# A change to a kernel

A Trainium2 kernel in raw Bass. Each change is traced through the code before it is run; then its result is given, and at the end why.

## The inputs

From the reference program:

~~~python
kernel_name = 'mk_gnn_resnorm_d4_gnn_r16_9bc49c'
~~~

The reference program's inputs, by name, type and shape:

~~~text
x: float32 [3125, 128]
src: int32 [50000]
dst: int32 [50000]
edge_attr_128: float32 [50000, 128]
edge_weight: float32 [50000]
L0_gnn_W1: float32 [128, 128]
L0_gnn_b1: float32 [128]
L0_gnn_W2: float32 [128, 128]
L0_gnn_b2: float32 [128]
L0_gnn_W3: float32 [128, 128]
L0_gnn_b3: float32 [128]
L1_gnn_weight_l: float32 [128, 128]
L1_gnn_weight_r: float32 [128, 128]
L1_gnn_att: float32 [1, 4, 32]
L1_gnn_bias: float32 [128]
L2_gnn_W_f: float32 [384, 128]
L2_gnn_b_f: float32 [128]
L2_gnn_W_s: float32 [384, 128]
L2_gnn_b_s: float32 [128]
L3_gnn_conv_W: float32 [10, 128, 128]
L3_gnn_conv_b: float32 [10, 128]
L3_gnn_ln_g: float32 [10, 128]
L3_gnn_ln_b: float32 [10, 128]
L3_gnn_res_W: float32 [128, 128]
L3_gnn_res_b: float32 [128]
L3_gnn_res_g: float32 [128]
L3_gnn_res_beta: float32 [128]
~~~

## The kernel

This version passes the check below. Parts that the changes do not touch are left out, as marked.

~~~python
import numpy as np
import concourse.bass as bass
from concourse import mybir
F32 = mybir.dt.float32
I32 = mybir.dt.int32
BF16 = mybir.dt.bfloat16
ALU = mybir.AluOpType
ACT = mybir.ActivationFunctionType
AX = mybir.AxisListType
N = 3125
E = 50000
D = 128
T = 125
NS = N // T
G = 6
NG = -(-N // G)
EB = 512
PARTS = 3
# ... lines 19 to 32 left out
class Semaphores:
    def __init__(self, nc):
        self.nc, self.taken, self.c, self.stages = nc, [], {}, 0
    def take(self, name):
        self.taken.append(self.nc.alloc_semaphore(name))
        return self.taken[-1]
# ... lines 39 to 57 left out
def constants(nc, c):
    s_c = c["sems"].take("constants_step")
# ... lines 60 to 70 left out
            o.link(nc.gpsimd.tensor_copy(c["ramp"][:, :], ramp_i))
# ... lines 72 to 80 left out
BW = 450
# ... lines 82 to 91 left out
def edge_lanes(nc, c, d, x_src, x_dst, x_w, x, columns):
    from contextlib import ExitStack
    with ExitStack() as ctx:
        def sb(name, shape, dt=F32):
            return ctx.enter_context(nc.sbuf_tensor(name, shape, dt))
# ... lines 97 to 150 left out
         s_lt, s_tab, s_p, s_lx, s_xt, s_xc) = (c["sems"].take("lanes_" + n) for n in names)
        s_row = [c["sems"].take(f"search_row_gathered_{k}") for k in range(GC)]
        s_gl = [c["sems"].take(f"lanes_gathered_{k}") for k in range(GC)]
        s_fix = c["sems"].take("lanes_made_local")
# ... lines 155 to 176 left out
        def _(pool):
# ... lines 178 to 212 left out
            for k in range(GC):
                pool.indirect_dma_start(lanes[:, k, 0:EL, :].rearrange("p e w -> p (e w)"), None, d["edges"][:, :],
                                        bass.IndirectOffsetOnAxis(ap=start_i[:, k:k + 1], axis=0)).then_inc(s_gl[k], 16)
# ... lines 216 to 225 left out
                t = nc.tensor.transpose(p_t[:, s // 4 % GC, s % 4, 0:T], xn[:, s, :], c["ident"][0:T, 0:T])
# ... lines 227 to 246 left out
                    m = nc.tensor.transpose(p_t[:, k, w, :], lanes[:, k, :, w], c["ident"][:, :])
                m.then_inc(s_lt, 1)
        @block.vector
        def _(dve):
# ... lines 251 to 304 left out
                i = vec.tensor_scalar(begun[:, k, :], c["ramp"][:, 0:UO], base[:, k:k + 1], None, ALU.is_ge)
# ... lines 306 to 308 left out
            for k in range(GC):
                dve.wait_ge(s_gl[k], 16)
                vec.tensor_scalar(lanes[:, k, 0:EL, 1], lanes[:, k, 0:EL, 1], own[:, 1, k:k + 1], None, ALU.subtract).then_inc(s_fix, 1)
def build_adjacency(nc, c, d, stage, ly):
    from contextlib import ExitStack
    with ExitStack() as ctx:
        def sb(name, shape, dt=F32):
            return ctx.enter_context(nc.sbuf_tensor(name, shape, dt))
# ... lines 317 to 341 left out
        (s_p, s_oh, s_mm, s_ev, s_om, s_oo, s_omm, s_oc, s_od, s_blk, s_loc, s_dg, s_xs, s_xp, s_xl, s_xv,
         s_af, s_ao, s_d, s_v, s_in, s_rt, s_n, s_t, s_c) = (c["sems"].take("build_" + n) for n in names)
# ... lines 344 to 354 left out
        def _(pool):
# ... lines 356 to 358 left out
            g.memset(more[:, :], -BIG).then_inc(s_p, 1)
            pool.wait_ge(s_p, 1)
            g.memset(xohr[:, T:T + 1], 1.0)
            g.memset(ohr[:, :, :, T:T + 1], 1.0).then_inc(s_p, 1)
            pool.wait_ge(s_p, 2)
            pool.sem_inc(s_oo, 1)
            for b in range(NSP):
                lo, hi = bounds(pool, b)
                with pool.Fori(lo, hi) as i:
                    wait_alone(pool, c, s_om, (i + 1) * 32)
                    wait_alone(pool, c, s_omm, i + 1)
                    g.tensor_tensor(local[:, :], more[:, 1:2], first_cell[:, :], ALU.subtract).then_inc(s_loc, 1)
                    g.tensor_scalar(xohr[:, 0:T], c["ramp"][:, 0:T], more[:, 0:1], None, ALU.is_equal)
                    wait_alone(pool, c, s_loc, i + 1)
                    g.tensor_scalar(xcell[:, :], c["ramp"][:, 0:CELLS], local[:, 0:1], more[:, 2:3], ALU.is_equal, ALU.mult).then_inc(s_oo, 1)
        @block.vector
        def _(dve):
            vec = nc.vector
            dve.wait_ge(s_p, 2)
# ... lines 378 to 389 left out
            for n, (b, j, u) in enumerate(units):
# ... lines 391 to 394 left out
                    vec.tensor_tensor(ohr[:, k, 0:m, 0:T], c["ramp"][:, 0:T].unsqueeze(1).to_broadcast([128, m, T]),
                                      tab[:, 0, g0:g0 + m].unsqueeze(2).to_broadcast([128, m, T]), ALU.is_equal)
                for q, g in enumerate(u):
                    i = vec.tensor_scalar(cell[:, k, q, :], c["ramp"][:, 0:CELLS], tab[:, 1, g:g + 1], tab[:, 2, g:g + 1], ALU.is_equal, ALU.mult)
                i.then_inc(s_oh, 1)
                if n == PLACED_AT:
# ... lines 401 to 403 left out
                    vec.tensor_scalar(steps[:, :], c["ramp"][0:1, 0:UO], float(EL), float(EL), ALU.mult, ALU.add).then_inc(s_xv, 1)
# ... lines 405 to 426 left out
        def _(pe):
            pe.wait_ge(s_p, 2)
# ... lines 429 to 465 left out
            nc.tensor.transpose(p_r, c["dinv_n"][:, :], c["ident"][0:T, 0:T]).then_inc(s_t, 1)
        @block.scalar
        def _(act):
# ... lines 469 to 480 left out
            def extras(b):
                lo, hi = bounds(act, b)
                with act.Fori(lo, hi) as i:
                    wait_alone(act, c, s_omm, i + 2)
                    wait_alone(act, c, s_od, i + 1)
                    nc.scalar.copy(xsum[:, :], xacc[:, 0:CELLS]).then_inc(s_oc, 1)
# ... lines 487 to 505 left out
            nc.scalar.copy(c["dinv_rows"][:, :], p_r).then_inc(s_c, 1)
            act.wait_ge(s_c, 1)
            act.dma_start(d["dinv"].rearrange("(s r) -> s r", r=T), c["dinv_rows"][:, :]).then_inc(c["dinv_stored"], 16)
        @block.sync
        def _(sp):
            ly.begin(sp, d)
            for b in range(NSP):
                lo, hi = bounds(sp, b)
                with sp.Fori(lo, hi) as i:
                    e0 = sp.value_load(c["extra_first"][0:1, bass.ds(i, 1)], min_val=0, max_val=E)
                    wait_alone(sp, c, s_oo, i + 1)
                    sp.dma_start(more[0:EL, :], d["edges"][bass.ds(e0, EL), :]).then_inc(s_om, 16)
                    sp.dma_start(first_cell[:, :], c["extra_cells"][:, bass.ds(i, 1)]).then_inc(s_om, 16)
                sp.wait_ge(s_blk, b + 1)
                first = ORDER[b] * BW
                sp.dma_start(c["degree_parts"][0:NS, first:first + BW], stage[T:T + 1, slot[b], :, :]).then_inc(s_dg, 16)
                sp.dma_start(d["adj"][ORDER[b]], stage[:, slot[b], :, :]).then_inc(s_st[slot[b]], 16)
            sp.wait_ge(s_dg, NSP * 16)
def shared_tensors(nc):
    def sb(name, shape, dt=F32):
        return nc.alloc_sbuf_tensor(name, shape, dt)
    return {
        "sems": Semaphores(nc),
        "ramp": sb("ramp", [128, 640]),
# ... lines 530 to 545 left out
    def sb(name, shape, dt=F32):
        return stack.enter_context(nc.sbuf_tensor(name, shape, dt))
# ... lines 548 to 554 left out
PQ = 4
# ... lines 556 to 561 left out
class EdgePath:
    def __init__(self, nc, c, d, ctx, x_src, x_dst, room):
        sb, pb = scope(nc, ctx)
# ... lines 565 to 572 left out
        self.after = sb("pairs_up_to_tile", [NS - 1, 1])
        self.unit, self.shift = (room[:, NS * D + k * KP:NS * D + (k + 1) * KP] for k in range(2))
        self.passed = room[0:NS - 1, NS * D + 2 * KP:NS * D + 3 * KP]
        self.work = sb("path_work", [128, 16 * 128])
# ... lines 577 to 587 left out
        (self.s_ls, self.s_ld, self.s_pad, self.s_rm, self.s_p, self.s_v, self.s_bl, self.s_cn, self.s_ps, self.s_gr, self.s_pk, self.s_sf, self.s_pr,
         self.s_pd, self.s_dl, self.s_tr, self.s_tc, self.s_st, self.s_sh, self.s_nb, self.s_bm, self.s_bt, self.s_bs, self.s_ba, self.s_bc, self.s_pt) = (
            c["sems"].take("path_" + n) for n in names)
# ... lines 591 to 661 left out
                    m = nc.tensor.transpose(turned[:, w, a, :], self.differs[:, w, a * KC:(a + 1) * KC], c["ident"][:, :])
# ... lines 663 to 668 left out
                    m = nc.tensor.matmul(turned[0:1, w, a, 0:KC], self.breaks[:, 2 + w, a, e:e + 1], c["ident"][0:KC, 0:KC], start=True, stop=True)
            m.then_inc(self.s_pt, 1)
    def vector(self, dve, n):
# ... lines 672 to 681 left out
        if n == 2:
            dve.wait_ge(self.s_cn, 1)
            self.o.link(vec.scalar_tensor_tensor(self.after[:, :], c["lane"][0:NS - 1, 0:1], 1.0, ps[0:NS - 1, 0, 0:1], ALU.add, ALU.add))
            vec.tensor_scalar(self.passed[:, :], c["ramp"][0:NS - 1, 0:KP], self.after[:, 0:1], None, ALU.is_ge).then_inc(self.s_ps, 1)
        if n == 4:
            dve.wait_ge(self.s_gr, 1)
            self.o.link(vec.tensor_tensor(self.unit[:, :], c["ramp"][:, 0:KP], ps[:, 1, 0:KP], ALU.subtract))
# ... lines 689 to 695 left out
        if n == 6:
            dve.wait_ge(self.s_pd, 1)
            vec.tensor_tensor(c["pair_dst"][:, :], ps[:, 2, 0:KP], self.shift[:, :], ALU.subtract).then_inc(self.s_dl, 1)
# ... lines 699 to 719 left out
READY = [[s for s in range(NS) if k < (s + 1) * T <= k + n] for k, n in SPANS]
WIDE = max(len(r) for r in READY)
# ... lines 722 to 726 left out
class Layers:
    def __init__(self, nc, c, ctx, tag, weights, vectors, norm, ring=None):
        sb, _ = scope(nc, ctx)
        self.c, self.tag, self.norm, self.weights, self.vectors = c, tag, norm, weights, vectors
        self.held = 0 if ring is None else HELD
        self.L = L = len(weights)
        self.nv = len(vectors)
        self.w = sb(tag + "_weights", [128, L, D])
        self.rows = sb(tag + "_vector_rows", [self.nv * L, D])
# ... lines 736 to 741 left out
    def take_weights(self):
        self.s_w = self.c["sems"].take(self.tag + "_weights_loaded")
    def take(self):
        self.s_a = [self.c["sems"].take(f"{self.tag}_adjacency_loaded_{k}") for k in range(2)]
    def make_ring(self, nc, ctx):
        sb, _ = scope(nc, ctx)
        self.ring = sb(self.tag + "_adjacency", [128, 2, NS, BW])
        self.take()
        self.s_first = [self.c["sems"].take(f"{self.tag}_first_adjacency_loaded_{k}") for k in range(FIRST_PARTS)]
# ... lines 751 to 753 left out
    def load_layer(self, eng, l):
        eng.dma_start(self.w[:, l, :], self.weights[l]).then_inc(self.s_w, 16)
        for r, v in enumerate(self.vectors):
            eng.dma_start(self.rows[r * self.L + l:r * self.L + l + 1, :], v[l].unsqueeze(0)).then_inc(self.s_w, 16)
# ... lines 758 to 771 left out
class NormTail:
    def __init__(self, nc, c, ctx, tag, other, work):
        sb, _ = scope(nc, ctx)
# ... lines 775 to 778 left out
        (self.s_t, self.s_c, self.s_sq, self.s_vr, self.s_ln, self.s_dv, self.s_o, self.s_e) = (c["sems"].take(f"{tag}_{n}") for n in (
# ... lines 780 to 782 left out
    def tensor_center(self, pe, j):
# ... lines 784 to 787 left out
        self.nc.tensor.matmul(self.center[:, 0:n], self.c["center_w"][:, :], self.t[:, j % 2, 0:n], start=True, stop=True).then_inc(self.s_c, 1)
# ... lines 789 to 792 left out
    def scalar(self, act, j):
# ... lines 794 to 797 left out
        act.wait_ge(self.s_c, j + 1)
# ... lines 799 to 812 left out
class NormHead:
    def __init__(self, nc, c, tag):
        self.nc, self.c = nc, c
        (self.s_t, self.s_c, self.s_sq, self.s_vr, self.s_ln, self.s_dv, self.s_o) = (c["sems"].take(f"{tag}_{n}") for n in (
# ... lines 817 to 819 left out
    def tensor_center(self, pe, j):
# ... lines 821 to 824 left out
        self.nc.tensor.matmul(self.center[j % 2][:, 0:n], self.c["center_w"][:, :], self.t[:, j % 2, 0:n], start=True, stop=True).then_inc(self.s_c, 1)
# ... lines 826 to 831 left out
    def scalar_squares(self, act, j):
        n = SPANS[j][1]
        act.wait_ge(self.s_c, j + 1)
# ... lines 835 to 843 left out
    def vector_sum(self, dve, j):
        c0, n = SPANS[j]
        if j >= 2:
            dve.wait_ge(self.s_c, j - 1)
# ... lines 848 to 852 left out
class NodesNorm:
    def __init__(self, nc, c, ctx, other, out):
        sb, _ = scope(nc, ctx)
        self.nc, self.c, self.other, self.out = nc, c, other, out
        self.t = sb("norm_work", [128, 2, BW])
        self.rows = sb("out_nodes", [T, 2, WIDE, D])
        self.sq = sb("out_squares", [T, WIDE, D])
        self.total = sb("out_feature_sum", [T, 2, WIDE])
        self.spread = sb("out_square_sum", [T, 2, WIDE])
        self.scale = sb("out_deviation", [T, 2, WIDE])
        (self.s_t, self.s_tt, self.s_m, self.s_c, self.s_sq, self.s_v, self.s_ln, self.s_dv, self.s_o) = (c["sems"].take(f"out_{n}") for n in (
            "sum_ready", "tiles_turned", "features_summed", "tiles_centred", "squares_ready", "squares_summed", "log_ready", "deviation_ready", "tiles_scaled"))
        self.s_st = [c["sems"].take(f"out_stored_{k}") for k in range(2)]
# ... lines 866 to 869 left out
    def tiles(self, j):
        k = len(READY[j])
        return self.rows[:, j % 2, 0:k, :], self.turned[j % 2][0:T, 0:k * D].rearrange("r (s f) -> r s f", f=D), k
    def tensor(self, pe, j):
        pe.wait_ge(self.s_t, j + 1)
        if j >= 2:
            pe.wait_ge(self.s_c, j - 1)
        for k, s in enumerate(READY[j]):
            i = self.nc.tensor.transpose(self.turned[j % 2][0:T, k * D:(k + 1) * D], self.c["x_t"][:, s * T:(s + 1) * T], self.c["ident"][:, :])
        i.then_inc(self.s_tt, 1)
    def scalar(self, act, j):
        rows, _, k = self.tiles(j)
        act.wait_ge(self.s_c, j + 1)
        if j >= 1:
            act.wait_ge(self.s_v, j)
        self.nc.scalar.activation(self.sq[:, 0:k, :], rows, ACT.Square).then_inc(self.s_sq, 1)
# ... lines 886 to 894 left out
    def vector(self, dve, j):
        rows, turned, k = self.tiles(j)
        vec = self.nc.vector
        dve.wait_ge(self.s_tt, j + 1)
        vec.tensor_reduce(self.total[:, j % 2, 0:k], turned, AX.X, ALU.add).then_inc(self.s_m, 1)
        dve.wait_ge(self.s_m, j + 1)
        if j >= 2:
            dve.wait_ge(self.s_st[j % 2], j // 2 * 16)
        vec.scalar_tensor_tensor(rows, self.total[:, j % 2, 0:k].unsqueeze(2).to_broadcast([T, k, D]), -1.0 / D, turned, ALU.mult, ALU.add).then_inc(self.s_c, 1)
# ... lines 904 to 907 left out
        dve.wait_ge(self.s_dv, j + 1)
        vec.tensor_tensor(rows, rows, self.scale[:, j % 2, 0:k].unsqueeze(2).to_broadcast([T, k, D]), ALU.mult).then_inc(self.s_o, 1)
    def store(self, sp, j):
        s0, k = READY[j][0], len(READY[j])
        sp.wait_ge(self.s_o, j + 1)
        sp.dma_start(self.out[s0 * T:(s0 + k) * T, :].rearrange("(s r) f -> r s f", r=T), self.rows[:, j % 2, 0:k, :]).then_inc(self.s_st[j % 2], 16)
    def stored(self, sp):
        for k in range(2):
            sp.wait_ge(self.s_st[k], 16 * len(range(k, NSP, 2)))
class TablesTail:
    def __init__(self, nc, c, d, ctx, norm, weights, rows, room, path):
# ... lines 919 to 929 stand in the diff
    def load(self, eng):
        for k, w in enumerate(self.weights):
            eng.dma_start(self.w[:, k * D:(k + 1) * D], w).then_inc(self.s_w, 16)
    def tensor(self, pe, j):
# ... lines 934 to 940 stand in the diff
                i = self.nc.tensor.matmul(ps[:, k, :], self.c["x_t"][:, s * T:(s + 1) * T], self.w[:, t * D:(t + 1) * D], start=True, stop=True)
            i.then_inc(self.s_m, 1)
# ... lines 943 to 962 stand in the diff
        sp.dma_start(self.table[s0 * T:(s0 + n) * T, :].rearrange("(s r) f -> r s f", r=T), self.out[:, j % 2, 0:n, :]).then_inc(self.s_st[j % 2], 16)
    def stored(self, sp):
        for k in range(2):
            sp.wait_ge(self.s_st[k], 16 * len(range(k, NSP, 2)))
class Residual:
    FROM, EVERY = 8, 3
    def __init__(self, nc, c, ctx, l):
        sb, pb = scope(nc, ctx)
        self.nc, self.c, self.l = nc, c, l
        self.sum = sb("identity_branch", [128, N])
        self.sq = sb("identity_squares", [128, BW])
        self.normed = sb("identity_normed", [128, BW])
        self.ps = pb("identity_psum", [128, 512])
        (self.s_y, self.s_sq, self.s_vr, self.s_ln, self.s_dv, self.s_nm, self.s_o, self.s_x) = (c["sems"].take("identity_" + n) for n in (
            "multiplied", "squares_ready", "variance_ready", "log_ready", "deviation_ready", "normed", "out", "added"))
    def use(self, w, vecs, eps, variance, L, nv):
        self.w, self.eps, self.variance = w, eps, variance
        self.row = [vecs[:, r * L + self.l:r * L + self.l + 1] for r in range(nv)]
# ... lines 981 to 1030 left out
def gcn_layers(nc, c, d, ly, tail, path=None, branch=None, nodes=None, tables=None, head=None):
    from contextlib import ExitStack
    L, tag, norm, w, ring, nv = ly.L, ly.tag, ly.norm, ly.w, ly.ring, ly.nv
    depth = L if branch is None else L - 1
    with ExitStack() as ctx:
        sb, pb = scope(nc, ctx)
        CM, BIAS = BW, 64
        vecs = sb(tag + "_vectors", [128, nv * L])
# ... lines 1039 to 1041 left out
        hp = pb(tag + "_node_psum", [128, 2, WIDE, D])
        op = pb(tag + "_out_psum", [128, 2, 512])
        vp = pb(tag + "_vector_psum", [128, 512])
        if norm:
            yb = sb(tag + "_normed", [128, CM])
            wm = sb(tag + "_weight_means", [128, 2, L])
# ... lines 1048 to 1051 left out
        (s_hm, s_hs, s_bs, s_br, s_cs, s_vt, s_bm, s_vec, s_sq, s_vr, s_dv, s_nm, s_ln, s_out, s_e) = (
            c["sems"].take(f"{tag}_{n}") for n in names)
# ... lines 1054 to 1056 left out
        if branch is not None:
            branch.use(w, vecs, eps, mp[:, 0, :], L, nv)
            nodes.use((vp, branch.ps), eps)
            head.use(nodes.t, (branch.sq, branch.normed), (branch.ps, op[:, 1, :]), (mp[:, 0, :], mp[:, 1, :]), eps)
        else:
            tail.use(path.ps[:, 0, :], path.ps[:, 1, :])
# ... lines 1063 to 1084 left out
        def _(pool):
            if path is not None:
                path.pool(pool)
# ... lines 1088 to 1090 left out
        def _(pe):
            if head is None:
                pe.wait_ge(ly.s_w, ly.loads)
# ... lines 1094 to 1096 left out
            nc.tensor.transpose(vp[:, 0:nv * L], ly.rows[:, :], c["ident"][0:nv * L, 0:nv * L]).then_inc(s_vt, 1)
            if norm:
                head.tensor_variance(pe, 0)
                pe.wait_ge(s_cs, 4)
                nc.tensor.matmul(vp[:, BIAS:BIAS + L], c["mean_w"][:, :], vecs[:, 0:L], start=True, stop=True).then_inc(s_bm, 1)
# ... lines 1102 to 1173 left out
        def _(act):
            if path is not None:
                path.loads(act)
# ... lines 1177 to 1187 left out
            for n, (l, b, c0, cols) in enumerate(blocks):
                row = [vecs[:, r * L + l:r * L + l + 1] for r in range(nv)]
                yk = y[:, n % 2, 0:cols]
                if not norm:
                    act.wait_ge(s_br, n + 1)
                    nc.scalar.activation(c["h_t"][:, c0:c0 + cols], yk, ACT.Relu, bias=row[0]).then_inc(s_out, 1)
                    path.stores(act, n)
# ... lines 1195 to 1216 left out
        def _(dve):
            vec = nc.vector
            vec.memset(eps[:, :], EPS).then_inc(s_e, 1)
            if head is None:
                dve.wait_ge(ly.s_w, ly.loads)
# ... lines 1222 to 1224 left out
            if norm:
# ... lines 1226 to 1229 left out
                vec.tensor_tensor(w[:, :, :], w[:, :, :], wm[:, 1, :].unsqueeze(2).to_broadcast([128, L, D]), ALU.subtract).then_inc(s_cs, 1)
                dve.wait_ge(s_vt, 1)
                vec.tensor_copy(vecs[:, :], vp[:, 0:nv * L]).then_inc(s_cs, 1)
            else:
                dve.wait_ge(s_vt, 1)
                vec.tensor_copy(vecs[:, :], vp[:, 0:nv * L]).then_inc(s_vec, 1)
            def scale(l, b):
                m = l * NSP + b
                s0, k = READY[b][0], len(READY[b])
                dve.wait_ge(s_hm, m + 1)
                vec.tensor_tensor(h[l % 2][:, s0:s0 + k, :], hp[0:T, m % 2, 0:k, :],
                                  c["dinv_n"][:, s0:s0 + k].unsqueeze(2).to_broadcast([T, k, D]), ALU.mult).then_inc(s_hs, 1)
            for b in range(NSP):
                if head is not None:
                    if b == 0:
# ... lines 1245 to 1247 left out
                        vec.tensor_tensor(vecs[:, 0:L], vecs[:, 0:L], vp[:, BIAS:BIAS + L], ALU.subtract).then_inc(s_vec, 1)
# ... lines 1249 to 1256 left out
            for n, (l, b, c0, cols) in enumerate(blocks):
# ... lines 1258 to 1264 left out
                if path is not None:
                    path.vector(dve, n)
# ... lines 1267 to 1294 left out
def attention(nc, c, d, att, rows, acc, meanwhile):
    from contextlib import ExitStack
    with ExitStack() as ctx:
        sb, pb = scope(nc, ctx)
        HW = HF + 1
        SW = HEADS * HW
        L = PQ * 128
        NL = HEADS * SB
        att_c = sb("att_column", [128, 1])
        att_bd = sb("att_by_head", [128, HEADS])
        first = sb("superblock_first_node", [T, NSB])
        others = sb("superblock_other_nodes", [T, NSB])
        breaks = sb("lane_breaks", [NL, 3, 4, 128], BF16)
# ... lines 1308 to 1314 stand in the diff
        u = sb("score_terms", [128, 3, L])
        select = sb("att_by_lane", [128, SB * (NL + 1)])
        up = sb("max_so_far", [NL, 128])
        lane_top = sb("lane_segment_max", [NL, 128])
        ends = sb("lane_end_max", [1, 2, HEADS, SB + 1])
        NE = HEADS * (SB + 1)
        run = sb("max_along_lanes", [1, 2, 2 * NE + 4])
        beside = sb("max_beside_lane_row", [1, 2, NL])
        side = sb("max_beside_lane", [NL, 2])
        half = sb("segment_max_left", [NL, 128])
# ... lines 1325 to 1332 left out
        p_z = pb("score_terms_psum", [128, 2, 512])
# ... lines 1334 to 1342 left out
        (s_in, s_p, s_ps, s_at, s_fs, s_fr, s_cl, s_oht, s_far, s_oh, s_z, s_lo, s_u, s_s, s_up, s_lt, s_r, s_rc, s_rn, s_bd,
         s_fl, s_dp, s_c, s_cc, s_hf, s_tp, s_d, s_k, s_kk, s_sl, s_x, s_w, s_wc, s_msg, s_A, s_rs, s_O) = (c["sems"].take("att_" + n) for n in names)
        s_g = [c["sems"].take(f"att_sources_gathered_{k}") for k in range(HOLD)]
        s_dr = [c["sems"].take(f"att_node_rows_loaded_{k}") for k in range(4)]
        s_bk = [c["sems"].take(f"att_breaks_loaded_{k}") for k in range(3)]
# ... lines 1348 to 1352 left out
        def _(pool):
            o = Order(pool, s_p)
# ... lines 1355 to 1361 left out
            for b in range(NPB):
                if b >= HOLD:
                    pool.wait_ge(s_msg, b - HOLD + 1)
                for q in range(PQ):
                    pool.indirect_dma_start(xj[:, b % HOLD, q, :], None, d["h_r"],
                                            bass.IndirectOffsetOnAxis(ap=c["pair_src"][:, b * PQ + q:b * PQ + q + 1], axis=0)).then_inc(s_g[b % HOLD], 16)
# ... lines 1368 to 1370 left out
        def _(sp):
            with nc.allow_non_contiguous_dma(reason="one value to a partition"):
                sp.dma_start(att_c[:, :], att.rearrange("o h f -> (h f) o")).then_inc(s_in, 16)
            for b in range(NPB):
# ... lines 1375 to 1385 left out
                sp.dma_start(dr[:, k, :], d["pair_dst"][b * PQ:(b + 1) * PQ, :].rearrange("k e -> (k e)").unsqueeze(0).to_broadcast([T, L])
                             ).then_inc(s_dr[k], 16)
            for b in range(NPB - 4, NPB):
                sp.wait_ge(s_dr[b % 4], 16 * (b // 4 + 1))
            for s in range(NSB - 3, NSB):
                sp.wait_ge(s_bk[s % 3], 16 * HEADS * (s // 3 + 1))
        @block.tensor
        def _(pe):
            def terms(b):
                tile = four(nc, pe, c["pair_tile"], b, NS - 1)
                pe.wait_ge(s_oht, b + 1)
                pe.wait_ge(s_g[b % HOLD], 16 * PQ * (b // HOLD + 1))
                if b >= 2:
                    pe.wait_ge(s_u, b - 1)
# ... lines 1400 to 1408 stand in the diff
                pe.wait_ge(s_u, b + 1)
                if s >= 2:
                    pe.wait_ge(s_d, s - 1)
                for q in range(PQ):
                    j = b % PER_SB * PQ + q
                    m = nc.tensor.matmul(p_s[0:NL, s % 2, 0:128], select[:, j * NL:(j + 1) * NL], u[:, b % 3, q * 128:(q + 1) * 128], start=j == 0, stop=j == SB - 1)
                m.then_inc(s_s, 1)
            def turn_ends(s):
                pe.wait_ge(s_lt, s + 1)
                if s >= 1:
                    pe.wait_ge(s_sl, s)
                nc.tensor.matmul(p_r[:, 0:NL], lane_top[:, 127:128], c["ident"][0:NL, 0:NL], start=True, stop=True)
                nc.tensor.matmul(p_r[:, NL:2 * NL], lane_top[:, 0:1], c["ident"][0:NL, 0:NL], start=True, stop=True).then_inc(s_r, 1)
            def turn_sides(s):
                pe.wait_ge(s_bd, s + 1)
                nc.tensor.matmul(p_c[:, 0:1], beside[0:1, 0, :], c["ones"][0:1, 0:1], start=True, stop=True)
                nc.tensor.matmul(p_c[:, 1:2], beside[0:1, 1, :], c["ones"][0:1, 0:1], start=True, stop=True
                                 ).then_inc(s_c, 1)
            def weights(s):
# ... lines 1428 to 1433 left out
                nc.tensor.transpose(p_w[:, 0:NL], wt[:, :], c["ident"][0:NL, 0:NL]).then_inc(s_w, 1)
# ... lines 1435 to 1460 left out
        def _(act):
            nc.scalar.preload_act_table_set(LOG_EXP)
            def copy_weights(b):
                act.wait_ge(s_w, b // PER_SB + 1)
# ... lines 1465 to 1467 left out
                nc.scalar.copy(msg[:, b % 2, :, :, HF:HW].rearrange("p q h o -> p q (h o)"), p_w[:, 0:NL].rearrange("p (h j) -> p j h", h=HEADS)[:, r:r + PQ, :]
                               ).then_inc(s_wc, 1)
            def onehots(b):
                if b >= 1:
                    act.wait_ge(s_oh, b)
                for q in range(PQ):
                    k = b * PQ + q
                    i = nc.scalar.activation(far[:, q, :], c["ramp"][:, 0:T], ACT.Abs, bias=c["pair_dst"][:, k:k + 1], scale=-1.0)
# ... lines 1476 to 1480 left out
            def sloped(b):
# ... lines 1482 to 1484 left out
                nc.scalar.activation(low[:, b % 2, :], p_z[:, b % 2, :], ACT.Copy, scale=SLOPE).then_inc(s_lo, 1)
            def copy_ends(s):
                act.wait_ge(s_r, s + 1)
                if s >= 1:
                    act.wait_ge(s_dp, s)
                    nc.scalar.copy(ends[:, 0, :, 0:1], run[:, (s - 1) % 2, 0:NE].rearrange("o (h j) -> o h j", h=HEADS)[:, :, SB:SB + 1])
                nc.scalar.copy(ends[:, 0, :, 1:SB + 1], p_r[:, 0:NL].rearrange("o (h j) -> o h j", h=HEADS))
                nc.scalar.copy(ends[:, 1, :, 0:SB], p_r[:, NL:2 * NL].rearrange("o (h j) -> o h j", h=HEADS)).then_inc(s_rc, 1)
# ... lines 1493 to 1497 left out
            def exponents(s):
                act.wait_ge(s_d, s + 1)
                if s >= 1:
                    act.wait_ge(s_w, s)
                nc.scalar.activation(wt[:, :], df[:, :], ACT.Exp).then_inc(s_x, 1)
            nc.scalar.activation(acc[:, :, :, :].rearrange("r w s f -> r (w s f)"), c["ramp"][0:T, 0:1].to_broadcast([T, 2 * NS * SW]), ACT.Copy, scale=0.0
# ... lines 1504 to 1519 left out
        def _(dve):
# ... lines 1521 to 1532 left out
            dve.wait_ge(s_p, 3)
# ... lines 1534 to 1536 left out
            def onehots_t(b):
# ... lines 1538 to 1540 left out
                vec.tensor_scalar(oht[:, b % 2, :], dr[:, b % 4, :], c["lane"][0:T, 0:1], None, ALU.is_equal).then_inc(s_oht, 1)
            def leaky(b):
# ... lines 1543 to 1545 left out
                vec.tensor_tensor(u[:, b % 3, :], low[:, b % 2, :], p_z[:, b % 2, :], ALU.max).then_inc(s_u, 1)
# ... lines 1547 to 1554 left out
            def along_lanes(s):
# ... lines 1556 to 1564 left out
                if s >= 1:
                    dve.wait_ge(s_c, s)
# ... lines 1567 to 1570 left out
                vec.tensor_tensor(fall[:, :], ends[:, 0, :, 0], back.rearrange("o (h j) -> o h j", h=HEADS)[:, :, 0], ALU.subtract).then_inc(s_fl, 1)
                dve.wait_ge(s_fl, s + 1)
                vec.tensor_scalar(drop[:, :], fall[:, :], 0.0, None, ALU.min).then_inc(s_dp, 1)
            def maxima(s):
                dve.wait_ge(s_c, s + 1)
# ... lines 1576 to 1583 left out
                vec.tensor_tensor(df[:, :], p_s[0:NL, s % 2, 0:128], top[:, :], ALU.subtract).then_inc(s_d, 1)
# ... lines 1585 to 1629 left out
class Bridge:
    def __init__(self, nc, c, ctx):
        sb, _ = scope(nc, ctx)
# ... lines 1633 to 1635 left out
        self.s_w, self.s_n = (c["sems"].take("bridge_" + n) for n in ("weights_loaded", "weights_negated"))
    def load(self, eng, nc, w_f, w_s, b_f, b_s, att_bias):
        for t in range(2):
            eng.dma_start(self.w[:, t, 0:D], w_f[t * D:(t + 1) * D, :]).then_inc(self.s_w, 16)
            eng.dma_start(self.w[:, t, D:2 * D], w_s[t * D:(t + 1) * D, :]).then_inc(self.s_w, 16)
        eng.dma_start(self.bias[:, 0:D], b_f.unsqueeze(0).to_broadcast([T, D])).then_inc(self.s_w, 16)
        eng.dma_start(self.bias[:, D:2 * D], b_s.unsqueeze(0).to_broadcast([T, D])).then_inc(self.s_w, 16)
        with nc.allow_non_contiguous_dma(reason="one value to a partition"):
            eng.dma_start(self.att_bias[:, :], att_bias.unsqueeze(1)).then_inc(self.s_w, 16)
    LOADS = 16 * 7
GROUPS = [(s, min(4, NS - s)) for s in range(0, NS, 4)]
def bridge(nc, c, d, br, acc, rows):
    from contextlib import ExitStack
    with ExitStack() as ctx:
        sb, pb = scope(nc, ctx)
# ... lines 1651 to 1665 left out
        (s_e, s_sm, s_sg, s_si, s_y, s_tt, s_t, s_c, s_sq, s_vr, s_ln, s_dv, s_o, s_mt, s_ms, s_f, s_sc) = (c["sems"].take("bridge_" + n) for n in names)
        s_p = [c["sems"].take(f"bridge_part_{k}_ready") for k in range(PARTS)]
        s_r = [c["sems"].take(f"bridge_rest_{k}_ready") for k in range(PARTS - 1)]
        s_st = [c["sems"].take(f"bridge_sources_stored_{k}") for k in range(2)]
# ... lines 1670 to 1673 left out
        def _(sp):
            for g, (s0, n) in enumerate(GROUPS):
                sp.wait_ge(s_sc, g + 1)
                sp.dma_start(d["p_src"][s0 * T:(s0 + n) * T, :].rearrange("(s r) f -> r s f", r=T), out[:, g % 2, 0:n, :]).then_inc(s_st[g % 2], 16)
# ... lines 1678 to 1680 left out
        def _(pe):
            def turn(g):
                s0, n = GROUPS[g]
# ... lines 1684 to 1687 left out
                    m = nc.tensor.transpose(p_t[:, k, 0:T], y[:, g % 2, k, :], c["ident"][0:T, 0:T])
                m.then_inc(s_tt, 1)
            def center(g):
# ... lines 1691 to 1694 left out
                nc.tensor.matmul(p_c[:, g % 2, 0:cols], c["center_w"][:, :], t[:, g % 2, 0:cols], start=True, stop=True).then_inc(s_c, 1)
# ... lines 1696 to 1701 left out
            def multiply(g):
                s0, n = GROUPS[g]
# ... lines 1704 to 1721 left out
        def _(act):
            nc.scalar.preload_act_table_set(LOG_EXP)
            def squares(g):
                cols = GROUPS[g][1] * T
                act.wait_ge(s_c, g + 1)
# ... lines 1727 to 1735 left out
            def sources(g):
# ... lines 1737 to 1740 left out
                nc.scalar.copy(out[:, g % 2, 0:n, :], p_m[:, 1, 0:n, :]).then_inc(s_sc, 1)
            def part(p, g):
                s0, n = GROUPS[g]
                act.wait_ge(s_f if p == 0 else s_r[p - 1], g + 1)
                nc.scalar.copy(rows[:, p, s0:s0 + n, :], full[:, g % 3, 0:n, :]).then_inc(s_p[p], 1)
# ... lines 1746 to 1759 left out
        def _(dve):
            vec = nc.vector
            vec.memset(eps[:, :], EPS).then_inc(s_e, 1)
            def normed(g):
                s0, n = GROUPS[g]
                a = acc[:, 0, s0:s0 + n, :].rearrange("r s (h f) -> r s h f", h=HEADS)
                vec.tensor_tensor(acc[:, 0, s0:s0 + n, :], acc[:, 0, s0:s0 + n, :], acc[:, 1, s0:s0 + n, :], ALU.add).then_inc(s_sm, 1)
# ... lines 1767 to 1775 left out
            def added(g):
                s0, n = GROUPS[g]
                dve.wait_ge(s_tt, g + 1)
                if g >= 2:
                    dve.wait_ge(s_c, g - 1)
                vec.scalar_tensor_tensor(t[:, g % 2, 0:n * T].rearrange("f (s r) -> f s r", r=T), p_t[:, 0:n, 0:T], br.att_bias[:, 0:1],
                                         c["x_t"][:, s0 * T:(s0 + n) * T].rearrange("f (s r) -> f s r", r=T), ALU.add, ALU.add).then_inc(s_t, 1)
            def scaled(g):
                s0, n = GROUPS[g]
                dve.wait_ge(s_dv, g + 1)
                vec.tensor_tensor(c["x_t"][:, s0 * T:(s0 + n) * T], p_c[:, g % 2, 0:n * T], sq[:, g % 2, 0:n * T], ALU.mult).then_inc(s_o, 1)
            def biased(g):
                n = GROUPS[g][1]
                dve.wait_ge(s_mt, g + 1)
                if g >= 3:
                    dve.wait_ge(s_p[2], g - 2)
                vec.tensor_tensor(full[:, g % 3, 0:n, :], p_m[:, 0, 0:n, :], br.bias[:, :].unsqueeze(1).to_broadcast([T, n, W]), ALU.add).then_inc(s_f, 1)
            def rest(p, g):
                s0, n = GROUPS[g]
                dve.wait_ge(s_p[p], g + 1)
                vec.tensor_tensor(full[:, g % 3, 0:n, :], full[:, g % 3, 0:n, :], rows[:, p, s0:s0 + n, :], ALU.subtract).then_inc(s_r[p], 1)
            normed(0)
            dve.wait_ge(br.s_w, br.LOADS)
# ... lines 1799 to 1813 left out
def gated_conv(nc, c, d, ea, w_f, w_s, rows, ly, room):
    from contextlib import ExitStack
    with ExitStack() as ctx:
        sb, pb = scope(nc, ctx)
        W = 2 * D
        we = sb("edge_weights", [128, W])
        near, wide = room
# ... lines 1821 to 1825 left out
        oht = sb("gate_node_onehot_t", [T, 2, PQ * 128], BF16)
# ... lines 1827 to 1833 left out
        p_z = pb("gate_core_psum", [128, 2, 2, 512])
# ... lines 1835 to 1837 left out
        (s_w, s_wn, s_cl, s_oh, s_oht, s_eT, s_et, s_z, s_zr, s_ab, s_ex, s_ln, s_sp, s_gt, s_msg, s_A, s_O, s_fin) = (
            c["sems"].take("gate_" + n) for n in names)
        s_g = [c["sems"].take(f"gate_sources_gathered_{k}") for k in range(4)]
        s_e = [c["sems"].take(f"gate_edges_loaded_{k}") for k in range(4)]
        s_dr = [c["sems"].take(f"gate_node_rows_loaded_{k}") for k in range(4)]
        block = ctx.enter_context(nc.Block())
        @block.gpsimd
        def _(pool):
            for b in range(NPB):
                if b >= 4:
                    pool.wait_ge(s_zr, b - 3)
                for q in range(PQ):
                    pool.indirect_dma_start(xj[:, b % 4, q, :], None, d["p_src"],
                                            bass.IndirectOffsetOnAxis(ap=c["pair_src"][:, b * PQ + q:b * PQ + q + 1], axis=0)).then_inc(s_g[b % 4], 16)
# ... lines 1852 to 1854 left out
        def _(sp):
            sp.dma_start(we[:, 0:D], w_f[2 * D:3 * D, :]).then_inc(s_w, 16)
            sp.dma_start(we[:, D:W], w_s[2 * D:3 * D, :]).then_inc(s_w, 16)
            for b in range(NPB):
# ... lines 1859 to 1866 left out
                for q in range(PQ):
                    sp.dma_start(e_n[:, k, q, :], ea[bass.ds(first[q], 128), :]).then_inc(s_e[k], 16)
                if 0 <= b - LAYERS_AT < ly.L:
                    ly.load_layer(sp, b - LAYERS_AT)
            sp.wait_ge(ly.s_w, ly.loads)
# ... lines 1872 to 1875 left out
        def _(pe):
            def transposes(b):
# ... lines 1878 to 1880 left out
                for q in range(PQ):
                    m = nc.tensor.transpose(p_e[:, b % 2, q * 128:(q + 1) * 128], e_n[:, b % 4, q, :], c["ident"][:, :])
                m.then_inc(s_eT, 1)
            def core(b):
# ... lines 1885 to 1889 left out
                for q in range(PQ):
                    o = p_z[:, b % 2, q // 2, (q % 2) * W:(q % 2 + 1) * W]
                    nc.tensor.matmul(o, e_t[:, b % 2, q * 128:(q + 1) * 128], we[:, :], start=True, stop=False)
                    for p in range(PARTS):
                        m = nc.tensor.matmul(o, oht[:, b % 2, q * 128:(q + 1) * 128], rows[:, p, bass.ds(tile[q], 1), :].rearrange("r o f -> r (o f)"),
                                             start=False, stop=p == PARTS - 1)
# ... lines 1896 to 1916 left out
        def _(act):
            nc.scalar.preload_act_table_set(LOG_EXP)
            def copy_edges(b):
# ... lines 1920 to 1922 left out
                nc.scalar.copy(e_t[:, b % 2, :], p_e[:, b % 2, :]).then_inc(s_et, 1)
# ... lines 1924 to 1930 left out
            nc.scalar.activation(c["h_t"][:, :], c["ramp"][:, 0:1].to_broadcast([128, N]), ACT.Copy, scale=0.0)
            nc.scalar.activation(odd[:, :], c["ramp"][:, 0:1].to_broadcast([128, N]), ACT.Copy, scale=0.0).then_inc(s_cl, 1)
# ... lines 1933 to 1947 left out
        def _(dve):
            vec = nc.vector
            dve.wait_ge(s_w, 32)
            vec.tensor_scalar(we[:, 0:D], we[:, 0:D], -1.0, None, ALU.mult).then_inc(s_wn, 1)
            def onehots(b):
# ... lines 1953 to 1955 left out
                vec.tensor_scalar(oht[:, b % 2, :], dr[:, b % 4, :], c["lane"][0:T, 0:1], None, ALU.is_equal).then_inc(s_oht, 1)
                if b >= 4:
                    dve.wait_ge(s_A, b - 3)
                vec.tensor_tensor(oh[:, b % 4, :, :], c["ramp"][:, 0:T].unsqueeze(1).to_broadcast([128, PQ, T]),
                                  c["pair_dst"][:, b * PQ:(b + 1) * PQ].unsqueeze(2).to_broadcast([128, PQ, T]), ALU.is_equal).then_inc(s_oh, 1)
            def add(b):
# ... lines 1962 to 1965 left out
                vec.tensor_tensor(z[:, b % 2, :, :], p_z[:, b % 2, :, :].rearrange("p a (b f) -> p (a b) f", b=2), xj[:, b % 4, :, :], ALU.add).then_inc(s_zr, 1)
# ... lines 1967 to 1977 left out
            def merge(b):
                node = four(nc, dve, c["pair_node"], b, N - T)
                dve.wait_ge(s_A, b + 1)
                for q in range(PQ):
                    k = b * PQ + q
                    dve.wait_ge(s_O, k - 1) if k >= 2 else dve.wait_ge(s_cl, 1)
                    o = (odd if q % 2 else c["h_t"])[:, bass.ds(node[q], T)]
# ... lines 1985 to 2008 left out
def graph_network(nc, a, out):
    from contextlib import ExitStack
    c = shared_tensors(nc)
    c["sems"].begin(c)
    d = dram_scratch(nc)
    constants(nc, c)
    c["adj_stored"] = [c["sems"].take(f"adjacency_columns_stored_{k}") for k in range(2)]
    c["dinv_loaded"], c["dinv_stored"] = c["sems"].take("dinv_loaded"), c["sems"].take("dinv_stored")
    L = a["L3_gnn_conv_W"].shape[0]
    deep = {n: [a["L3_gnn_" + n][l] for l in range(L)] for n in ("conv_W", "conv_b", "ln_g", "ln_b")}
    layers, middle = ExitStack(), ExitStack()
# ... lines 2020 to 2026 stand in the diff
        c["dinv_rows"] = sb("dinv_rows", [NS, T])
        ly = Layers(nc, c, held, "gcn", [a[f"L0_gnn_W{i}"] for i in (1, 2, 3)], [[a[f"L0_gnn_b{i}"] for i in (1, 2, 3)]], False, columns)
        with ExitStack() as ctx:
            sb, _ = scope(nc, ctx)
            c["degree_parts"] = sb("degree_parts", [NS, NSP * BW])
            c["lane_words"] = sb("lane_words", [128, 3, 128 * GC])
            c["extra_bounds"] = sb("extra_bounds", [1, NSP + 1], I32)
            c["extra_cells"] = sb("extra_cells", [128, UO])
            c["extra_column"] = sb("extra_column", [1, UO], I32)
            c["extra_first"] = sb("extra_first", [1, UO], I32)
# ... lines 2037 to 2041 left out
        path = EdgePath(nc, c, d, held, a["src"], a["dst"], near)
        norm = NormTail(nc, c, held, "norm0", c["x_t"], path.work)
        gcn_layers(nc, c, d, ly, norm, path=path, tables=TablesTail(nc, c, d, held, norm, (a["L1_gnn_weight_l"], a["L1_gnn_weight_r"]), rows, near, path))
    c["sems"].end()
    wf, ws = a["L2_gnn_W_f"], a["L2_gnn_W_s"]
    with middle:
        sb, _ = scope(nc, middle)
# ... lines 2049 to 2051 left out
        attention(nc, c, d, a["L1_gnn_att"], rows, acc,
                  lambda sp: br.load(sp, nc, wf, ws, a["L2_gnn_b_f"], a["L2_gnn_b_s"], a["L1_gnn_bias"]))
        target = sb("gate_target_rows", [T, PARTS, NS, 2 * D], BF16)
        bridge(nc, c, d, br, acc, target)
        c["sems"].end()
        lz.take_weights()
        gated_conv(nc, c, d, a["edge_attr_128"], wf, ws, target, lz, (near, wide))
    c["sems"].end()
    with layers as ctx:
        lz.make_ring(nc, ctx)
        branch = Residual(nc, c, ctx, L)
# ... lines 2063 to 2066 left out
def kernel(**inputs):
# ... lines 2068 to 2073 left out
    for name in _INS:
        a = _np.ascontiguousarray(inputs[name])
        if name == 'edge_attr_128':
            rows = _np.zeros((E + EB, D), a.dtype)
            rows[:E] = a
            a = rows
# ... lines 2080 to 2085 left out
~~~

## The check

Each version is built for the chip and then run in the instruction-level simulator with its race detector on. The run must end, and the outputs must be finite and agree with the reference within bounds. A version can fail by a data race, a semaphore race, a deadlock, NaN or inf, wrong values, a read of memory that it has not written, or a refusal by the build. The simulator fills memory that was never written with NaN and refuses most reads of bytes that still belong to an earlier tile. The race detector takes semaphore waits and drains, with what follows from them, as order. Queue order serves between TensorE's matmuls and transposes, except in the row-tile case below; on another engine it does not order a compute instruction's write after an earlier compute instruction's read, whatever the distance. It also counts as data races, when nothing orders them, two engines on one PSUM bank and 32-partition quadrant, reads included; two matmuls from different row tiles of one tiling mode into one bank and quadrant; and two Pool instructions in which different Q7 cores both read or both write the same 16 partitions, the cores being counted from each operand's start partition. A wait on an engine's compute instruction covers its earlier compute instructions. Most reads of SBUF or PSUM bytes last written under another tensor's name are refused, padding included.

## Change 1, to the kernel above

~~~diff
--- before.py
+++ after.py
@@ -919,11 +919,10 @@
         sb, _ = scope(nc, ctx)
         self.nc, self.c, self.norm, self.weights, self.rows, self.table = nc, c, norm, weights, rows, d["h_r"]
         self.w = sb("gat_weights", [128, 2 * D])
-        self.rest = path.work[0:T, 3 * BW:3 * BW + WIDE * D].rearrange("r (t f) -> r t f", t=WIDE)
         self.out = path.floats[0:T, :, :, :]
         self.room = room[0:T, 0:NS * D].rearrange("r (s f) -> r s f", s=NS)
-        self.s_w, self.s_m, self.s_p, self.s_r, self.s_c = (c["sems"].take("gat_" + n) for n in (
-            "weights_loaded", "tiles_multiplied", "parts_ready", "rest_ready", "sources_copied"))
+        self.s_w, self.s_m, self.s_p, self.s_c = (c["sems"].take("gat_" + n) for n in (
+            "weights_loaded", "tiles_multiplied", "targets_copied", "sources_copied"))
         self.s_st = [c["sems"].take(f"gat_sources_stored_{k}") for k in range(2)]
     def use(self, ps):
         self.target, self.source = ps[0:T, 0, :, :], ps[0:T, 1, :, :]
@@ -934,7 +933,8 @@
         if j == 0:
             pe.wait_ge(self.s_w, 32)
         else:
-            pe.wait_ge(self.s_r, 2 * j - 1)
+            pe.wait_ge(self.s_p, j)
+            pe.wait_ge(self.s_c, j)
         pe.wait_ge(self.norm.s_o, j + 1)
         for t, ps in enumerate((self.target, self.source)):
             for k, s in enumerate(READY[j]):
@@ -943,20 +943,13 @@
     def scalar(self, act, j):
         s0, n = READY[j][0], len(READY[j])
         act.wait_ge(self.s_m, 2 * j + 1)
-        self.nc.scalar.copy(self.rows[:, 0, s0:s0 + n, :], self.target[:, 0:n, :]).then_inc(self.s_p, 1)
-        for p in (1, 2):
-            act.wait_ge(self.s_r, 2 * j + p)
-            self.nc.scalar.copy(self.rows[:, p, s0:s0 + n, :], self.rest[:, 0:n, :]).then_inc(self.s_p, 1)
+        self.nc.scalar.copy(self.rows[:, s0:s0 + n, :], self.target[:, 0:n, :]).then_inc(self.s_p, 1)
     def vector(self, dve, j):
         s0, n = READY[j][0], len(READY[j])
         dve.wait_ge(self.s_m, 2 * j + 2)
         if j >= 2:
             dve.wait_ge(self.s_st[j % 2], j // 2 * 16)
         self.nc.vector.tensor_copy(self.out[:, j % 2, 0:n, :], self.source[:, 0:n, :]).then_inc(self.s_c, 1)
-        dve.wait_ge(self.s_p, 3 * j + 1)
-        self.nc.vector.tensor_tensor(self.rest[:, 0:n, :], self.target[:, 0:n, :], self.rows[:, 0, s0:s0 + n, :], ALU.subtract).then_inc(self.s_r, 1)
-        dve.wait_ge(self.s_p, 3 * j + 2)
-        self.nc.vector.tensor_tensor(self.rest[:, 0:n, :], self.rest[:, 0:n, :], self.rows[:, 1, s0:s0 + n, :], ALU.subtract).then_inc(self.s_r, 1)
     def store(self, sp, j):
         s0, n = READY[j][0], len(READY[j])
         sp.wait_ge(self.s_c, j + 1)
@@ -1308,7 +1301,7 @@
         passes = sb("lane_passes", [1, NSB, 2, HEADS, SB + 1], BF16)
         xj = sb("source_rows", [128, HOLD, PQ, D])
         dr = sb("att_node_rows", [T, 4, L], BF16)
-        oht = sb("att_node_onehot_t", [T, 2, L], BF16)
+        oht = sb("att_node_onehot_t", [T, 2, L])
         far = sb("node_distance", [128, PQ, T])
         oh = sb("att_node_onehot", [128, 4, PQ, T])
         low = sb("score_terms_sloped", [128, 2, L])
@@ -1400,9 +1393,7 @@
                 for q in range(PQ):
                     o = p_z[:, b % 2, q * 128:(q + 1) * 128]
                     nc.tensor.matmul(o, xj[:, b % HOLD, q, :], c["ident"][:, :], start=True, stop=False, is_transpose=True)
-                    for p in range(PARTS):
-                        m = nc.tensor.matmul(o, rows[:, p, bass.ds(tile[q], 1), :].rearrange("r o f -> r (o f)"), oht[:, b % 2, q * 128:(q + 1) * 128],
-                                             start=False, stop=p == PARTS - 1)
+                    m = nc.tensor.matmul(o, rows[:, bass.ds(tile[q], 1), :].rearrange("r o f -> r (o f)"), oht[:, b % 2, q * 128:(q + 1) * 128], start=False, stop=True)
                 m.then_inc(s_z, 1)
             def scores(b):
                 s = b // PER_SB
@@ -2020,7 +2011,7 @@
     lz = Layers(nc, c, layers, "deep", deep["conv_W"] + [a["L3_gnn_res_W"]], [deep["conv_b"] + [a["L3_gnn_res_b"]], deep["ln_g"] + [a["L3_gnn_res_g"]],
                                                                               deep["ln_b"] + [a["L3_gnn_res_beta"]]], True)
     near = middle.enter_context(nc.sbuf_tensor("near_room", [128, PARTS * NS * D // 2], F32))
-    rows = near[0:T, :].bitcast(BF16).rearrange("r (p s f) -> r p s f", p=PARTS, s=NS)
+    rows = near[0:T, 0:NS * D].rearrange("r (s f) -> r s f", s=NS)
     with ExitStack() as held:
         sb, _ = scope(nc, held)
         columns = sb("adjacency_columns", [128, 2, NS, BW])
~~~

### Trace

Step 1. The diff, hunk by hunk.
- `TablesTail.__init__`: drops `self.rest` (a view of `path.work`) and semaphore `s_r`; `s_p` is renamed.
- `TablesTail.tensor`: for j >= 1 the wait `s_r >= 2j-1` becomes `s_p >= j` and `s_c >= j`.
- `scalar` and `vector`: three ScalarE copies per j become one into 3-D `rows`; two VectorE subtractions with their `s_p` waits go.
- `attention`: `oht` goes from BF16 to fp32, [125, 2, 512].
- `terms`: three bf16 matmuls per q become one fp32 matmul with `stop=True`.
- `graph_network`: `rows` becomes `near[0:T, 0:NS * D]` in fp32.

Step 2. Removed names. `rest` and `s_r` stood in `__init__`, `tensor`, `scalar` and `vector`, and all those uses go. `store`, `stored`, `load` and `use` name neither. The calls from `gcn_layers` are in lines left out, and no printed line outside the class names `tables.s_r`. The unpacking has four targets and four strings, so it builds.

Step 3. Spans and widths. With BW = 450 and N = 3125 there are seven spans. READY sizes are 3, 4, 3, 4, 4, 3, 4, which sum to 25, so WIDE = 4. One half of `ps` holds 4*128 = 512 fp32 words, or 2048 bytes, exactly one bank's capacity. Target and source are separate halves of that tensor.

Step 4. Does PE overwrite the target or source half too early?
- j = 0: PE waits `s_w >= 32`. The target matmuls bring s_m to 1 and the source ones to 2.
- ScalarE waits s_m >= 1 and copies the target (s_p = 1). VectorE waits s_m >= 2 and copies the source (s_c = 1).
- j = 1: PE waits s_p >= 1 and s_c >= 1, so both readers have finished. s_m goes to 3, then 4; ScalarE waits 3 and VectorE waits 4.
- j = 3: PE waits 3 and 3; the readers wait 7 and 8.
- j = 6: PE waits 6 and 6; s_m ends at 14, s_p at 7 and s_c at 7.
Each increment sits on the reading instruction itself, and `s_p` now rises once per j, matching the new wait of j. The old target reader on VectorE is gone, so nothing else printed needs covering. This handover is complete.

Step 5. Could a bank be shared by two engines? While PE writes the source half of j, ScalarE may read the target half, which lies in the other bank. VectorE reads the source only after s_m >= 2j+2, and PE returns only after both copies. With the subtractions removed, VectorE no longer reads the target half at all, so there is less sharing than before.

Step 6. Deadlock? PE(j) needs ScalarE(j-1) and VectorE(j-1), which need PE(j-1). VectorE(j) for j >= 2 also needs `s_st[j % 2] >= j // 2 * 16`: at j = 2 it needs 16 from the store of j = 0, whose own wait is s_c >= 1. At j = 6 it needs 48 from stores 0, 2 and 4. No cycle arises here, and the waits form a subset of progress already made.

Step 7. What else did the removed waits cover? ScalarE waited for `s_r`, a VectorE event, and VectorE waited for `s_p`, a ScalarE event. ScalarE(j) still waits s_m >= 2j+1, behind PE's `self.norm.s_o >= j + 1`, which covers VectorE through the scaling of span j. So a later ScalarE square over the norm's work area is ordered after that read. In the other direction, VectorE(j) waits s_m >= 2j+2, behind PE's `s_p >= j`, so ScalarE through its copy of j-1 is covered. `NormTail`'s own vector method is in left-out lines and is not judged. The piece of `path.work` from word 1350 to 1862 that held `rest` simply has no user in `TablesTail` now.

Step 8. Where do the new rows lie? `near_room` has 3*25*128/2 = 4800 fp32 words. New rows cover words 0 to 3199, with tile s at s*128. Old rows covered 0 to 4799, so the new range is inside the old one. `unit`, `shift` and `passed` start at word NS*D = 3200, just past the new rows; the old third part overlapped them and the new layout does not. `TablesTail.room` names words 0 to 3199 but no method of the class uses it. Could a late path reader of words 0 to 3199 be hit in a new place? ScalarE's copy of tile 24 now reaches word 3199, where old part 1 for tile 24 also ended, written at the same j but later in it. For tile 12 the words are 1536 to 1663, within the old parts' range. Left-out path lines could only matter if they used that area; every printed path slice begins at 3200.

Step 9. Are all rows written before the read? Tiles 0 to 24 on partitions 0 to 124 are written by seven copies, and `attention` reads `rows[:, bass.ds(tile[q], 1), :]` on the same partitions, with `four(..., NS - 1)` naming 24 as the bound. Both uses are views of one tensor, `near_room`. The phases are in separate functions with their own blocks.

Step 10. Operands of the new matmul. The stationary side is [125, 128] fp32 and the moving side [125, 128] fp32; the output `o` is [128, 128] fp32. Contraction is 125 on both sides. A 4-byte element at tile*512 bytes is aligned. Mixed dtypes are not a concern because `oht` was widened along with rows. The register-held offset was already on the stationary operand. Nothing in the Trainium skill's account forbids it for fp32.

Step 11. Accumulation. The first instruction is `start=True, stop=False, is_transpose=True` on fp32 `xj`. The Trainium skill's PSUM page says an fp32 transpose sets the written bits on its output, unlike bf16 or fp8 ones. The following `start=False` matmul therefore adds. The next q clears the bank's bits, but the q before it is already finished, so its data stays. `m` is always assigned and `m.then_inc(s_z, 1)` still lands on the last matmul for q = 3. One increment per b, as before.

Step 12. Values. The old sum of three bf16 parts approximated fp32; the new copy holds fp32 itself, and the one-hot is exactly 0 or 1. `ALU.is_equal` writes fp32 from bf16 `dr`, which is legal in SBUF. Accuracy should be no worse than before.

Step 13. Space. `oht` grows from 2048 to 4096 bytes per partition, and `near_room` is unchanged. HOLD and some tensors are not printed, so no total is formed. The gcn phase holds `columns` alone at 2*25*450*4 = 90000 bytes, which `attention` does not hold, so a 2 KiB growth looks tolerable there.

Step 14. Weighing. No printed line yields a fault. The riskiest new access is PE's rewrite of the target half, closed by `pe.wait_ge(self.s_p, j)` with `pe.wait_ge(self.s_c, j)`. What remains is the unseen norm ordering from step 7 and the space growth. The forecast is a pass.

Verdict before the run: it passes the check (chance of passing: 86 in 100).

### Result

The version was refused by the build.

~~~text
AssertionError: a register-held lhsT / LDWEIGHTS address is not supported with float32 operands
  line 2043, in graph_network: attention(nc, c, d, a["L1_gnn_att"], rows, acc,
  line 1385, in attention: @block.tensor
  line 1450, in _: terms(i)
  line 1396, in terms: m = nc.tensor.matmul(o, rows[:, bass.ds(tile[q], 1), :].rearrange("r o f -> r (o f)"), oht[:, b % 2, q * 128:(q + 1) * 128], start=False, stop=True)
~~~

## Trying a fix

The build refuses the matmul in `terms`, called from `attention`: its lhsT may not have a register-held address with float32 operands. `tile[q]` comes from `four(nc, pe, c["pair_tile"], b, NS - 1)`, and `rows[:, bass.ds(tile[q], 1), :]` is the stationary operand. The offset was there before the change, but `rows` was BF16; the fp32 view of `near` in `graph_network`, with fp32 `oht`, set the fault off. Step 10 of the trace had accepted this access. A repair that keeps fp32 `rows` as the stationary operand has to give PE fp32 weights at a fixed address. Swapping the operands would turn the output to edges by features, which `leaky` and `scores` do not take. VectorE can select the tiles in `onehots_t` before `s_oht`. Words 3200 to 4223 of `near_room` hold two sets of 4 * 128 words. The register-held operand in `core` of `gated_conv` is the moving one and BF16, so it stays.

~~~diff
--- before.py
+++ after.py
@@ -1286,5 +1286,5 @@
 BRIDGE_AT = 30
 HOLD = BEHIND + 6
-def attention(nc, c, d, att, rows, acc, meanwhile):
+def attention(nc, c, d, att, rows, picked, acc, meanwhile):
     from contextlib import ExitStack
     with ExitStack() as ctx:
@@ -1386,5 +1386,4 @@
         def _(pe):
             def terms(b):
-                tile = four(nc, pe, c["pair_tile"], b, NS - 1)
                 pe.wait_ge(s_oht, b + 1)
                 pe.wait_ge(s_g[b % HOLD], 16 * PQ * (b // HOLD + 1))
@@ -1394,5 +1393,5 @@
                     o = p_z[:, b % 2, q * 128:(q + 1) * 128]
                     nc.tensor.matmul(o, xj[:, b % HOLD, q, :], c["ident"][:, :], start=True, stop=False, is_transpose=True)
-                    m = nc.tensor.matmul(o, rows[:, bass.ds(tile[q], 1), :].rearrange("r o f -> r (o f)"), oht[:, b % 2, q * 128:(q + 1) * 128], start=False, stop=True)
+                    m = nc.tensor.matmul(o, picked[:, b % 2, q, :], oht[:, b % 2, q * 128:(q + 1) * 128], start=False, stop=True)
                 m.then_inc(s_z, 1)
             def scores(b):
@@ -1530,4 +1529,7 @@
                 if b >= 2:
                     dve.wait_ge(s_z, b - 1)
+                tile = four(nc, dve, c["pair_tile"], b, NS - 1)
+                for q in range(PQ):
+                    vec.tensor_copy(picked[:, b % 2, q, :], rows[:, bass.ds(tile[q], 1), :].rearrange("r o f -> r (o f)"))
                 vec.tensor_scalar(oht[:, b % 2, :], dr[:, b % 4, :], c["lane"][0:T, 0:1], None, ALU.is_equal).then_inc(s_oht, 1)
             def leaky(b):
@@ -2013,4 +2015,5 @@
     near = middle.enter_context(nc.sbuf_tensor("near_room", [128, PARTS * NS * D // 2], F32))
     rows = near[0:T, 0:NS * D].rearrange("r (s f) -> r s f", s=NS)
+    picked = near[0:T, NS * D:(NS + 2 * PQ) * D].rearrange("r (k q f) -> r k q f", k=2, q=PQ)
     with ExitStack() as held:
         sb, _ = scope(nc, held)
@@ -2041,5 +2044,5 @@
         acc = wide[0:T, :].rearrange("r (w s f) -> r w s f", w=2, s=NS)
         br = Bridge(nc, c, middle)
-        attention(nc, c, d, a["L1_gnn_att"], rows, acc,
+        attention(nc, c, d, a["L1_gnn_att"], rows, picked, acc,
                   lambda sp: br.load(sp, nc, wf, ws, a["L2_gnn_b_f"], a["L2_gnn_b_s"], a["L1_gnn_bias"]))
         target = sb("gate_target_rows", [T, PARTS, NS, 2 * D], BF16)
~~~

PE now reads `picked` at a fixed address, so the refused operand is gone. The increment of `s_oht` follows the four copies on VectorE and covers them. `picked` has the parity of `oht`, so the left-out waits that guard `oht` likely guard it too. No space is added: 4224 words fit in 4800. The risks are the registers that `four` takes on VectorE, a left-out use of `near_room`'s tail, and a fault in the first fp32 run that the build refusal hid. Chance of passing: 82 in 100.

The patched version passed the check.

The run confirms that the refusal is gone and that nothing else failed the check; it was not run on a chip. The patch cures the fault and keeps the fp32 rows, at four more VectorE copies per `b`. "which `leaky` and `scores` do not take" is false for `leaky`, an elementwise maximum; `scores` needs features on partitions. The wait that guards `picked` need not be guessed: the patch's context shows `dve.wait_ge(s_z, b - 1)` for `b >= 2` before the copies, and that count comes only after `terms(b - 2)`, the last reader of the same half.

## Why change 1 failed

The builder accepts a register-held stationary address for a bf16 operand and refuses it for a float32 one. This rule comes from the message and from the kernel before the change, which built with the same offset; it is not taken from a skill page. Until the change, `near[0:T, :].bitcast(BF16)` protected the lines in `terms`. The transpose's fp32 stationary operand, `xj[:, b % HOLD, q, :]`, is indexed by Python numbers.

On a chip. The build refuses this version, so no program exists and nothing reaches a chip.

The trace in hindsight. Step 10 went wrong. It saw both facts but treated them apart: it assumed that an offset accepted for bf16 is accepted for fp32, and closed on the absence of a rule.

The printed kernel gave a hint, though not the rule. It reads its rows as three bf16 parts in both `attention` and `gated_conv`. In `gated_conv` they are the moving operand, so the one printed lhsT with a register offset was the one in `terms`, and there it was bf16.

Step 14 repeated the miss by naming the PE rewrite of the target half as the riskiest access, when the new dtype at a dynamic stationary address was. Step 2 concluded too much with "so it builds": four targets and four strings show only that the unpacking runs. The counts in steps 3, 4, 6 and 13 hold on recounting, and so do the row ranges in step 8. Of the path slices in step 8, though, only `unit` begins at word 3200; `shift` and `passed` begin `KP` and `2 * KP` words later, still past the new rows. In step 7 the last word of `rest` is 1861, since 1862 is the end bound of the slice. The patched version keeps the change's `TablesTail` waits, and it passed with them, which agrees with steps 4 to 6.

To carry over. When a change widens a matmul's stationary operand from bf16 to fp32, check whether its address is held in a register, as with `bass.ds(tile[q], 1)`: this builder refuses that pair although it accepts the same offset with bf16.
